# A change to a kernel

A Trainium2 kernel in raw Bass. Each change is traced through the code before it is run; then its result is given, and at the end why.

## The inputs

From the reference program:

~~~python
kernel_name = 'mk_seq_postln_d1_jaxref_r4_444ed0'
_drawn_inputs = setup_inputs
def setup_inputs(seed: int=0):
    np.random.seed(seed)
    _w = jnp.asarray
    def _L0_attn_setup():
        import jax, jax.numpy as jnp
        import numpy as np
        STAGES = 3
        CAUSAL = True
        def sine_positional_encoding(T, D, dtype=jnp.float32):
            pos = jnp.arange(T, dtype=dtype)[:, None]
            i = jnp.arange(D)[None, :]
            angle = pos / jnp.power(jnp.asarray(10000.0, dtype), (2 * (i // 2)).astype(dtype) / D)
            return jnp.where(i % 2 == 0, jnp.sin(angle), jnp.cos(angle))
        key = jax.random.key(seed)
        kX, kWp, kbp, kWf, kbf = jax.random.split(key, 5)
        B, T, D = (4, 1024, 256)
        X = jax.random.normal(kX, (B, T, D), dtype=jnp.float32)
        Wp = jax.random.normal(kWp, (D, (STAGES + 1) * D), dtype=jnp.float32) / np.sqrt(D)
        bp = jnp.zeros(((STAGES + 1) * D,), dtype=jnp.float32)
        Wf = jax.random.normal(kWf, (D, STAGES * D), dtype=jnp.float32) / np.sqrt(D)
        bf = jnp.zeros((STAGES * D,), dtype=jnp.float32)
        return {'X': X, 'Wp': Wp, 'bp': bp, 'Wf': Wf, 'bf': bf}
    _L0_attn_in = _L0_attn_setup()
    def _L0_ffn_setup():
        import jax, jax.numpy as jnp
        import numpy as np
        DIM = 256
        HIDDEN = 768
        SCALE = 1.0 / 127.0
        def _dequant(w_int, dtype):
            return w_int.astype(dtype) * jnp.asarray(SCALE, dtype)
        key = jax.random.key(seed)
        k_x, k_g, k_u, k_d = jax.random.split(key, 4)
        x = jax.random.normal(k_x, (4, 512, DIM), dtype=jnp.float32)
        w_gate = jax.random.randint(k_g, (HIDDEN, DIM), -127, 128, dtype=jnp.int32)
        w_up = jax.random.randint(k_u, (HIDDEN, DIM), -127, 128, dtype=jnp.int32)
        w_down = jax.random.randint(k_d, (DIM, HIDDEN), -127, 128, dtype=jnp.int32)
        return {'x': x, 'w_gate': w_gate, 'w_up': w_up, 'w_down': w_down}
    _L0_ffn_in = _L0_ffn_setup()
    _d = {'L0_attn_X': _L0_attn_in['X'], 'L0_attn_Wp': _L0_attn_in['Wp'], 'L0_attn_bp': _L0_attn_in['bp'], 'L0_attn_Wf': _L0_attn_in['Wf'], 'L0_attn_bf': _L0_attn_in['bf'], 'L0_ffn_w_gate': _L0_ffn_in['w_gate'], 'L0_ffn_w_up': _L0_ffn_in['w_up'], 'L0_ffn_w_down': _L0_ffn_in['w_down']}
    _x0 = _d['L0_attn_X']
    _d['L0_attn_X'] = jax.random.normal(jax.random.fold_in(jax.random.key(seed), 1), (4, 2048, 256), dtype=_x0.dtype)
    del _x0
    return _d
def setup_inputs(seed=0):
    import zlib
    import numpy as np
    out = dict(_drawn_inputs(seed))
    spreads = {'L0_attn_bp': (0.0, 0.1), 'L0_attn_bf': (0.0, 0.1)}
    factors = {}
    for name, (base, spread) in spreads.items():
        noise = np.random.default_rng([zlib.crc32(name.encode()), seed]).standard_normal(out[name].shape)
        drawn = base * np.exp(spread * noise) if base else spread * noise
        out[name] = jnp.asarray(drawn.astype(out[name].dtype))
    for name, factor in factors.items():
        out[name] = (out[name] * factor).astype(out[name].dtype)
    return out
~~~

## The kernel

This version passes the check below. Parts that the changes do not touch are left out, as marked.

~~~python
from contextlib import ExitStack
import numpy as np
import concourse.bass as bass
from concourse import mybir
F32 = mybir.dt.float32
F16 = mybir.dt.float16
I32 = mybir.dt.int32
ALU = mybir.AluOpType
ACT = mybir.ActivationFunctionType
AX_X = mybir.AxisListType.X
P = 128
SEG = (4, 8, 12, 15, 16)
LAG = 2
NB, T, D = 4, 2048, 256
NS = 3
NA = T // P
NG, CG = 4, 64
NSUB, CS = 4, 16
W = NB * CG
SW = NB * CS
PIECES = ((0, SW // 2), (SW // 2, SW)) + tuple((u * SW, (u + 1) * SW) for u in range(1, NSUB))
KT = D // P
NL = 2 * P
HID = 768
HM = HID // P
NTOK = NB * P
EPS = 1e-5
BSC = 2.0 ** -3
XS = 2.0 ** 10
HS = 2.0 ** -2
QS = 1.0 / 127.0
def program(nc, XT, X, WPG, BPG, WF, BFC, BFR, POSR, EF, EI, STEP, SEL, FLIP, ONES, IDENT, WGT, WUT, WDT, OUT):
    fscr = nc.dram_tensor("filter_rows", [NS * D, NL * 2], F16)
    y3scr = nc.dram_tensor("attn_out", [NG, P, NA * W], F32)
    fscr_ap, y3_ap = fscr.ap(), y3scr.ap()
    whole = ExitStack()
    wg = whole.enter_context(nc.sbuf_tensor("wg", [P, KT, HID], F16))
    wu = whole.enter_context(nc.sbuf_tensor("wu", [P, KT, HID], F16))
    wd = whole.enter_context(nc.sbuf_tensor("wd", [P, HM, D], F16))
    w_in = whole.enter_context(nc.semaphore("w_in"))
    w_cast = whole.enter_context(nc.semaphore("w_cast"))
    with ExitStack() as ctx:
        def sb(name, shape, dt=F32):
            return ctx.enter_context(nc.sbuf_tensor(name, shape, dt))
        def sem(name):
            return ctx.enter_context(nc.semaphore(name))
        def psum(name):
            return ctx.enter_context(nc.psum_tensor(name, [P, 512], F32))
        xp = sb("xp", [P, NA, NS + 1, W])
        yh = sb("yh", [P, NA, W], F16)
# ... lines 51 to 53 left out
        ei = sb("ei", [P, 2, T])
        step = sb("step", [P, NA - 1, P // 2], F16)
        sel = sb("sel", [P, NA, P], F16)
        flip = sb("flip", [P, P], F16)
        wf = sb("wf", [P, 2, NS * D])
        wp = sb("wp", [P, KT, NG, (NS + 1) * CG])
        bp = sb("bp", [P, NG, (NS + 1) * CG])
        bfr = sb("bfr", [P, NS * D])
        bfc = sb("bfc", [P, NS * D // P])
        xt = sb("xt", [P, 2, KT, NB, P])
        prod = sb("prod", [P, 2, 2, 2 * W])
        gz = sb("gz", [P, 3, 2, W])
        pv = sb("pv", [P, W])
        pb = sb("pb", [P, W], F16)
        junk = sb("junk", [P, 4, W], F16)
        nrm = sb("nrm", [P, len(SEG)])
        nsum = sb("nsum", [P, 1])
        ebits = sb("ebits", [P, 1], I32)
        scl = sb("scl", [P, 1], I32)
        iscl = sb("iscl", [P, 1], I32)
        ones = sb("ones", [P, P])
        spare = toep[:].rearrange("p u c l -> p (u c l)")
        posr = spare[:, 0:4 * P].bitcast(F32).rearrange("p (h l) -> p h l", h=2)
        ftmp = spare[:, 4 * P:4 * P + 2 * NS * D].bitcast(F32)
        frow = spare[:, 4 * P + 2 * NS * D:4 * P + 2 * NS * D + 6 * 2 * NL].rearrange("p (m l h) -> p m l h", m=6, h=2)
        wi = xp[:, 10:15].rearrange("p a s w -> p (a s w)").bitcast(I32)[:, 0:6 * HID].rearrange("p (q h) -> p q h", q=3)
        bank = [psum(f"bank{i}") for i in range(8)]
        b_state, b_copy, b_pre = bank[4], bank[5:7], bank[7]
        dsum = xp[:, :, 0, :].bitcast(F16).rearrange("p a (u h w) -> p a u h w", u=NSUB, h=2)
        scale = scl[:, 0:1].bitcast(F32)
        unscale = iscl[:, 0:1].bitcast(F32)
        s_const = sem("s_const")
        s_wf = sem("s_wf")
        s_tab = sem("s_tab")
        f_done = sem("f_done")
        f_zero = sem("f_zero")
        f_tmp = sem("f_tmp")
        f_hi = sem("f_hi")
        f_rows = sem("f_rows")
        f_stored = sem("f_stored")
        xt_in = [sem(f"xt_in{k}") for k in range(2)]
        toep_in = [sem(f"toep_in{k}") for k in range(NSUB)]
        proj_done = sem("proj_done")
        proj_used = sem("proj_used")
        nrm_part = sem("nrm_part")
        nrm_ready = sem("nrm_ready")
        norm_done = sem("norm_done")
        ebits_ready = sem("ebits_ready")
        scale_ready = sem("scale_ready")
# ... lines 103 to 116 left out
        gated = sem("gated")
# ... lines 118 to 120 left out
        def _(sp):
            for k in range(4):
                sp.sem_inc(y3_out[k], 16)
            sp.dma_start(wf[:], WF).then_inc(s_wf, 16)
            sp.dma_start(posr[:], POSR).then_inc(s_wf, 16)
            sp.dma_start(bfc[:], BFC).then_inc(s_wf, 16)
            for a in range(2):
                sp.dma_start(xt[:, a], XT[:, :, a]).then_inc(xt_in[a], 16)
            sp.wait_ge(f_rows, 6)
            sp.dma_start(fscr_ap.rearrange("(m p) l -> p m l", p=P),
                         frow[:].rearrange("p m l h -> p m (l h)")).then_inc(f_stored, 16)
            sp.dma_start(wi[:, 0].rearrange("p (k h) -> p k h", k=KT), WGT).then_inc(w_in, 16)
            sp.dma_start(wi[:, 1].rearrange("p (k h) -> p k h", k=KT), WUT).then_inc(w_in, 16)
            sp.dma_start(wi[:, 2].rearrange("p (k h) -> p k h", k=HM), WDT).then_inc(w_in, 16)
            sp.wait_ge(f_stored, 16)
            with sp.Fori(0, NG) as g:
                for a in range(2, NA):
                    sp.wait_ge(proj_done, g * NA + a - 1 + 1)
                    sp.dma_start(xt[:, a % 2], XT[:, :, a]).then_inc(xt_in[a % 2], 16)
                with sp.Fori(0, NS) as i:
                    n = g * NS + i
                    for u in range(NSUB):
                        sp.wait_ge(toep_done, n * NSUB + u + 1)
                        src = bass.AP(tensor=fscr_ap.tensor, offset=(i * D + g * CG + u * CS) * (2 * NL),
                                      ap=[[2, P], [2 * NL, CS], [1, 2 * P]])
                        sp.dma_start(toep[:, u], src).then_inc(toep_in[u], 16)
                for a in range(2):
                    sp.wait_ge(proj_done, g * NA + NA + 1)
                    sp.dma_start(xt[:, a], XT[:, :, a]).then_inc(xt_in[a], 16)
                for q in range(4):
                    sp.wait_ge(gated, g * NS * NA + (NS - 1) * NA + 4 * q + 4 + 1)
                    sp.dma_start(y3_ap[bass.ds(g, 1)].rearrange("o p (a w) -> p (o a) w", w=W)[:, 4 * q:4 * q + 4],
                                 xp[:, 4 * q:4 * q + 4, 0]).then_inc(y3_out[q], 16)
            for q in range(4):
                sp.wait_ge(y3_out[q], (NG + 1) * 16)
            for a in range(2):
                sp.wait_ge(xt_in[a], (NG * NA // 2 + 1) * 16)
        @block.tensor
        def _(pe):
# ... lines 160 to 163 left out
            for m in range(6):
                for h in range(2):
                    mm = pe.matmul(bank[m][:, 0:P], wf[:, h, m * P:(m + 1) * P],
                                   posr[:, h, :], start=(h == 0), stop=(h == 1))
                mm.then_inc(f_done, 1)
            pe.wait_ge(s_const, 48)
            pe.wait_ge(f_tmp, 6)
            with pe.Fori(0, NG) as g:
                for a in range(NA):
                    pair = 2 - 2 * (a % 2)
                    pe.wait_ge(proj_used, g * NA + max(a - 1, 0) + 1)
                    if a == 1:
                        pe.wait_ge(gated, g * NS * NA + 1)
                    pe.wait_ge(xt_in[a % 2], g * (NA // 2 * 16) + (a // 2 + 1) * 16)
                    for b in range(NB):
                        for k in range(KT):
                            mm = pe.matmul(bank[pair + b // 2][:, (b % 2) * W:(b % 2 + 1) * W],
                                           xt[:, a % 2, k, b, :], wp[:, k, bass.ds(g, 1), :],
                                           start=(k == 0), stop=(k == KT - 1))
                    mm.then_inc(proj_done, 1)
                with pe.Fori(0, NS) as i:
                    n = g * NS + i
                    pe.wait_ge(nrm_ready, n + 1)
                    pe.matmul(b_pre[:, 0:1], ones[:], nsum[:], start=True, stop=True).then_inc(norm_done, 1)
                    for u in range(NSUB):
# ... lines 189 to 191 left out
                        for c in range(CS):
                            if c == 0 or (u == 0 and c == CS // 2):
                                piece = u + 2 if u else c // (CS // 2) + 1
                                pe.wait_ge(yh_ready, n * len(PIECES) + piece)
                                pe.wait_ge(yl_ready, n * len(PIECES) + piece)
                            lag = toep[:, u, c, :].rearrange("p (t h) -> p h t", h=2)
                            cols = slice((u * CS + c) * NB, (u * CS + c + 1) * NB)
# ... lines 199 to 201 left out
                            mm = pe.matmul(dst, lag[:, 1], yh[:, :, cols], start=False, stop=True)
                        mm.then_inc(toep_done, 1)
                    pe.wait_ge(s_tab, 96)
                    for k in range(NA + LAG):
                        if k < NA - 1:
                            pe.wait_ge(st_copied, n * (NA - 1) + k + 1)
                            for q, (e, y) in enumerate(((0, yh), (0, yl), (2, yh))):
                                for h in range(2):
                                    mm = pe.matmul(b_state[:, h * W:(h + 1) * W], ef[:, k, e + h, :], y[:, k, :],
                                                   start=(k == 0 and q == 0 and h == 0),
                                                   stop=(k == NA - 2 and q == 2), skip_group_check=True)
                            mm.then_inc(st_done, 1)
                        if k == 0:
                            for a in range(NA - 1):
                                for y in (yh, yl):
                                    mm = pe.matmul(b_pre[0:P // 2, 0:W], step[:, a, :], y[:, a, :],
                                                   start=(a == 0 and y is yh), stop=(a == NA - 2 and y is yl))
                            mm.then_inc(pre_done, 1)
                        if k >= LAG:
                            a = k - LAG
                            dst = bank[a % 2][:, 0:W]
                            if a <= 1:
                                pe.wait_ge(toep_low, n * NSUB + NSUB)
                            else:
                                pe.wait_ge(gated, n * NA + a - 1 + 1)
                            for h in range(2):
                                mm = pe.matmul(dst, flip[:], dsum[:, a, :, h, :],
                                               start=(h == 0), stop=(h == 1 and a == 0))
                            if a >= 1:
                                if a == 1:
                                    pe.wait_ge(pb_ready, n + 1)
                                pe.matmul(dst, sel[0:P // 2, a, :], pb[0:P // 2, :], start=False, stop=False)
                                pe.wait_ge(gz_ready, n * (NA - 1) + a + 1)
                                for h in range(2):
                                    mm = pe.matmul(dst, ei[:, h, a * P:(a + 1) * P], gz[:, (a - 1) % 3, h, :],
                                                   start=False, stop=(h == 1))
                            mm.then_inc(inv_done, 1)
        @block.scalar
        def _(act):
            act.sem_inc(nrm_part, len(SEG))
            act.sem_inc(st_copied, 1)
            act.dma_start(wp[:], WPG).then_inc(s_const, 16)
            act.dma_start(bp[:], BPG.partition_broadcast(P)).then_inc(s_const, 16)
            act.dma_start(ones[:], ONES).then_inc(s_const, 16)
            act.dma_start(bfr[:], BFR.partition_broadcast(P)).then_inc(s_tab, 16)
            act.dma_start(step[:], STEP).then_inc(s_tab, 16)
            act.dma_start(sel[:], SEL).then_inc(s_tab, 16)
            act.dma_start(flip[:], FLIP).then_inc(s_tab, 16)
            act.dma_start(ef[:], EF).then_inc(s_tab, 16)
            act.dma_start(ei[:], EI).then_inc(s_tab, 16)
            for m in range(6):
                act.wait_ge(f_tmp, m + 1)
                act.wait_ge(f_zero, 1)
                nc.scalar.activation(frow[:, m, 0:P, 0], ftmp[:, m * P:(m + 1) * P], ACT.Copy).then_inc(f_hi, 1)
            act.wait_ge(w_in, 48)
            for wt, q in ((wg, 0), (wu, 1), (wd, 2)):
                nc.scalar.activation(wt[:].rearrange("p k h -> p (k h)"), wi[:, q], ACT.Copy).then_inc(w_cast, 1)
            def square(seg, before):
                act.wait_ge(nrm_part, before + len(SEG))
                first, end = (0,) + SEG, SEG
                nc.scalar.activation(junk[:, 0:end[seg] - first[seg]], xp[:, first[seg]:end[seg], 0, :], ACT.Square,
                                     accum_out=nrm[:, seg:seg + 1]).then_inc(nrm_part, 1)
            with act.Fori(0, NG) as g:
                for seg, end in enumerate(SEG):
                    act.wait_ge(proj_used, g * NA + end + 1)
                    square(seg, g * (len(SEG) * (NS + 1)) + seg)
                with act.Fori(0, NS) as i:
                    n = g * NS + i
                    squares = g * (len(SEG) * (NS + 1)) + i * len(SEG) + len(SEG)
                    act.wait_ge(scale_ready, n + 1)
                    for c0, c1 in PIECES:
                        nc.scalar.activation(yh[:, :, c0:c1], xp[:, :, 0, c0:c1], ACT.Copy,
                                             scale=scale).then_inc(yh_ready, 1)
                    for u in range(NSUB):
                        act.wait_ge(toep_done, n * NSUB + u + 1 + NSUB)
                        for h in range(2):
                            cols = slice(h * SW // 2, (h + 1) * SW // 2)
                            last = nc.scalar.activation(
                                dsum[:, :, u, 0, cols].rearrange("p a (c b) -> p c a b", b=NB),
                                bank[2 * (u % 2) + h][:, :].rearrange("p (c a b) -> p c a b", c=8, b=NB), ACT.Copy)
                        last.then_inc(toep_high, 1)
                    for k in range(NA - 1):
                        act.wait_ge(st_done, n * (NA - 1) + k + 1)
                        act.wait_ge(mult_done, n * (NA - 1) + max(k - 1, 0) + 1)
                        nc.scalar.copy(b_copy[k % 2][:, :], b_state[:, :]).then_inc(st_copied, 1)
                        if k == 1:
                            act.wait_ge(pv_ready, n + 1)
                            nc.scalar.activation(pb[0:P // 2, :], pv[0:P // 2, :], ACT.Copy).then_inc(pb_hi, 1)
                        if k in (7, 11):
                            seg = (k - 7) // 4
                            act.wait_ge(gated, n * NA + SEG[seg] + 1)
                            square(seg, squares + seg)
                    for seg in (2, 3, 4):
                        act.wait_ge(gated, n * NA + SEG[seg] + 1)
                        square(seg, squares + seg)
        @block.vector
        def _(dve):
            dve.sem_inc(gated, 1)
            dve.sem_inc(proj_used, 1)
            dve.sem_inc(mult_done, 1)
            nc.vector.memset(frow[:, :, P:NL, :], 0.0).then_inc(f_zero, 1)
            dve.wait_ge(s_wf, 48)
            for m in range(6):
                dve.wait_ge(f_done, m + 1)
                nc.vector.tensor_scalar(ftmp[:, m * P:(m + 1) * P], bank[m][:, 0:P],
                                        bfc[:, m:m + 1], None, ALU.add).then_inc(f_tmp, 1)
            for m in range(6):
                dve.wait_ge(f_hi, m + 1)
                nc.vector.tensor_tensor(frow[:, m, 0:P, 1], ftmp[:, m * P:(m + 1) * P],
                                        frow[:, m, 0:P, 0], ALU.subtract).then_inc(f_rows, 1)
            dve.wait_ge(s_const, 48)
            with dve.Fori(0, NG) as g:
                for a in range(NA):
                    if a % 4 == 0:
                        dve.wait_ge(y3_out[a // 4], g * 16 + 16)
                        dve.wait_ge(nrm_part, g * (len(SEG) * (NS + 1)) + (a // 4 + 1 if a < 12 else len(SEG)))
                    if a == 10:
                        dve.wait_ge(w_cast, 3)
                    dve.wait_ge(proj_done, g * NA + a + 1 + 1)
                    for h in range(2):
                        last = nc.vector.tensor_tensor(
                            xp[:, a].rearrange("p s (c b) -> p (s c) b", b=NB)[:, :, 2 * h:2 * h + 2],
                            bank[2 - 2 * (a % 2) + h][:, :].rearrange("p (b c) -> p c b", b=2),
                            bp[:, bass.ds(g, 1), :].rearrange("p o c -> p (o c)").unsqueeze(2).broadcast_to(
                                [P, (NS + 1) * CG, 2]), ALU.add)
                    last.then_inc(proj_used, 1)
                with dve.Fori(0, NS) as i:
                    n = g * NS + i
                    dve.wait_ge(nrm_part, g * (len(SEG) * (NS + 1)) + i * len(SEG) + 2 * len(SEG))
                    nc.vector.tensor_reduce(nsum[:], nrm[:], AX_X, ALU.add).then_inc(nrm_ready, 1)
                    dve.wait_ge(norm_done, n + 1)
                    nc.vector.tensor_scalar(ebits[:], b_pre[:, 0:1].bitcast(I32), 24, None,
                                            ALU.logical_shift_right).then_inc(ebits_ready, 1)
                    dve.wait_ge(ebits_ready, n + 1)
                    nc.vector.tensor_scalar(scl[:], ebits[:], -float(1 << 23), float(199 << 23), ALU.mult, ALU.add)
# ... lines 337 to 339 left out
                    for q, (c0, c1) in enumerate(PIECES):
                        dve.wait_ge(yh_ready, n * len(PIECES) + q + 1)
                        nc.vector.scalar_tensor_tensor(
                            out=yl[:, :, c0:c1], in0=xp[:, :, 0, c0:c1], scalar=scale,
                            in1=yh[:, :, c0:c1], op0=ALU.mult, op1=ALU.subtract).then_inc(yl_ready, 1)
                    def spread(t, rep):
                        v = t.unsqueeze(1).unsqueeze(3).broadcast_to([P, rep, CG, NB])
                        return v
# ... lines 348 to 357 left out
                    for k in range(NA + LAG):
# ... lines 359 to 367 left out
                        if k == 0:
                            dve.wait_ge(pre_done, n + 1)
                            nc.vector.scalar_tensor_tensor(
                                out=pv[0:P // 2, :].rearrange("p (c b) -> p c b", b=NB),
                                in0=b_pre[0:P // 2, 0:W].rearrange("p (c b) -> p c b", b=NB), scalar=BSC,
                                in1=bfr[0:P // 2, bass.ds(i * D + g * CG, CG)].unsqueeze(2).broadcast_to(
                                    [P // 2, CG, NB]), op0=ALU.mult, op1=ALU.mult).then_inc(pv_ready, 1)
                        if k == 1:
                            dve.wait_ge(pb_hi, n + 1)
                            nc.vector.tensor_tensor(pb[32:64, :], pv[32:64, :], pb[32:64, :],
                                                    ALU.subtract).then_inc(pb_ready, 1)
                        if k >= LAG:
                            a = k - LAG
                            dve.wait_ge(inv_done, n * NA + a + 1 + 1)
                            nc.vector.scalar_tensor_tensor(
                                out=xp[:, a, 0, :], in0=bank[a % 2][:, 0:W], scalar=unscale,
                                in1=xp[:, a, bass.ds(i + 1, 1), :].rearrange("p o w -> p (o w)"),
                                op0=ALU.mult, op1=ALU.mult).then_inc(gated, 1)
        @block.gpsimd
        def _(pool):
            pool.sem_inc(gz_ready, 1)
            with pool.Fori(0, NG) as g:
                with pool.Fori(0, NS) as i:
                    n = g * NS + i
                    for k in range(NA - 1):
                        pool.wait_ge(mult_done, n * (NA - 1) + k + 1 + 1)
                        pool.wait_ge(inv_done, n * NA + max(k - 1, 0) + 1)
                        pa, pbt = prod[:, k % 2, 0], prod[:, k % 2, 1]
                        nc.gpsimd.tensor_tensor(gz[:, k % 3, 0], pa[:, 0:W], pbt[:, W:2 * W], ALU.add)
                        nc.gpsimd.tensor_tensor(gz[:, k % 3, 1], pbt[:, 0:W], pa[:, W:2 * W],
                                                ALU.subtract).then_inc(gz_ready, 1)
    with ExitStack() as ctx:
        def sb(name, shape, dt=F32):
            return ctx.enter_context(nc.sbuf_tensor(name, shape, dt))
        def sem(name):
            return ctx.enter_context(nc.semaphore(name))
        def psum(name):
            return ctx.enter_context(nc.psum_tensor(name, [P, 512], F32))
        ident = sb("ident", [P, P])
        ya = sb("ya", [P, 2, NG, W])
        xr = sb("xr", [P, 2, NB, D])
        x1 = sb("x1", [P, 2, NB, D])
        x1n = sb("x1n", [P, 3, NB, D])
        xh = sb("xh", [P, 2, KT, NTOK], F16)
        xl = sb("xl", [P, 2, KT, NTOK], F16)
        sg = sb("sg", [P, 3, NTOK])
# ... lines 414 to 423 left out
        tick = sb("tick", [P, 1])
        b_t = [psum(f"bt{k}") for k in range(KT)]
        b_g = [psum(f"bg{k}") for k in range(2)]
        b_u = [psum(f"bu{k}") for k in range(2)]
        b_d = [psum(f"bd{k}") for k in range(2)]
        id_in = sem("id_in")
        ya_in = [sem(f"ya_in{k}") for k in range(2)]
        xr_in = [sem(f"xr_in{k}") for k in range(2)]
        x1_ready = sem("x1_ready")
        stats = sem("stats")
        mean_ready = sem("mean_ready")
        var_ready = sem("var_ready")
        rstd = sem("rstd")
# ... lines 437 to 456 left out
        def _(sp):
            for par in range(2):
                sp.sem_inc(out_done[par], 16)
            def load(k, par):
                sp.dma_start(ya[:, par], yview[:, bass.ds(k, 1)].rearrange("p o g w -> p (o g) w")).then_inc(ya_in[par], 16)
                sp.dma_start(xr[:, par], xview[:, bass.ds(k, 1)].rearrange("p o b d -> p (o b) d")).then_inc(xr_in[par], 16)
            load(0, 0)
            load(1, 1)
            for k in range(3):
                sp.wait_ge(x1_ready, k + 1)
                load(k + 2, k % 2)
            def store(k, par):
                sp.wait_ge(oo_ready, k * NB + NB + 1)
                sp.dma_start(oview[:, bass.ds(k, 1)].rearrange("p o b d -> p (o b) d"), oo[:, par]).then_inc(out_done[par], 16)
            with sp.Fori(0, NA // 2 - 3) as kk:
                for par in range(2):
                    k = kk * 2 + par
                    sp.wait_ge(x1_ready, k + 4)
                    load(k + 5, 1 - par)
                    store(k, par)
            for k in range(NA - 6, NA):
                if k + 5 < NA:
                    sp.wait_ge(x1_ready, k + 4)
                    load(k + 5, 1 - k % 2)
                store(k, k % 2)
            sp.wait_ge(out_done[0], (NA // 2 + 1) * 16)
            sp.wait_ge(out_done[1], (NA // 2 + 1) * 16)
        def rounds(fori, body):
            with fori(0, 2) as q:
                for r in range(1, 7):
                    body(q * 6 + r, r % 2, r % 3)
            for k in range(13, NA):
                body(k, k % 2, k % 3)
        def ahead(k, d):
            return not isinstance(k, int) or k + d < NA
        def first(k):
            return isinstance(k, int) and k == 0
        def add_x(eng, r2):
            eng.tensor_tensor(x1[:, r2].rearrange("p b (g c) -> p b g c", g=NG),
                              ya[:, r2].rearrange("p g (c b) -> p b g c", b=NB),
                              xr[:, r2].rearrange("p b (g c) -> p b g c", g=NG), ALU.add).then_inc(x1_ready, 1)
        def count1(k):
            return 3 if first(k) else k * 2 + 2
        def count2(k):
            return k * 2 + 3 if ahead(k, 2) else NA + k
        @block.tensor
        def _(pe):
            def transposes(k, r3):
                pe.wait_ge(x1n_ready, k * NB + NB)
                if not first(k):
                    pe.wait_ge(xl_ready, k * KT)
                for t in range(KT):
                    for b in range(NB):
                        mm = pe.transpose(b_t[t][:, b * P:(b + 1) * P], x1n[:, r3, b, t * P:(t + 1) * P], ident[:])
                    mm.then_inc(tr_done, 1)
            def gate_up(k, r2, m):
                for wt, bk, free, done in ((wg, b_g, sg_ready, g_done), (wu, b_u, hf_ready, u_done)):
                    if m >= 2 or not first(k):
                        pe.wait_ge(free, k * HM + m - 1)
                    for t in range(KT):
                        for y in (xh, xl):
                            mm = pe.matmul(bk[m % 2][:, :], wt[:, t, m * P:(m + 1) * P], y[:, r2, t, :],
                                           start=(t == 0 and y is xh), stop=(t == KT - 1 and y is xl))
                    mm.then_inc(done, 1)
            def down(k, r2):
                pe.wait_ge(hh_ready, k * HM + HM)
                pe.wait_ge(hl_ready, k * HM + HM)
                pe.wait_ge(zz_ready, k * 2 + 1)
                for b in range(NB):
                    for m in range(HM):
                        for h in (hh, hl):
                            mm = pe.matmul(b_d[b // 2][:, (b % 2) * D:(b % 2 + 1) * D],
                                           h[:, r2, m, b * P:(b + 1) * P], wd[:, m, :],
                                           start=(m == 0 and h is hh), stop=(m == HM - 1 and h is hl))
                    if b % 2:
                        mm.then_inc(d_done, 1)
            def step(k, r2, r3):
                pe.wait_ge(xh_ready, k * KT + KT)
                pe.wait_ge(xl_ready, k * KT + KT)
                for m in range(HM):
                    gate_up(k, r2, m)
                    if m == 1:
                        if ahead(k, 1):
                            transposes(k + 1, (r3 + 1) % 3)
                        if not first(k):
                            down(k - 1, 1 - r2)
            pe.wait_ge(id_in, 16)
            transposes(0, 0)
            step(0, 0, 0)
            rounds(pe.Fori, step)
            down(NA - 1, (NA - 1) % 2)
        @block.scalar
        def _(act):
            def split_x(k, par):
                act.wait_ge(tr_done, k * KT + KT)
                for t in range(KT):
                    nc.scalar.activation(xh[:, par, t, :], b_t[t][:, :], ACT.Copy, scale=XS).then_inc(xh_ready, 1)
            def silu(k, m):
                act.wait_ge(g_done, k * HM + m + 1)
                if m >= 3 or not first(k):
                    act.wait_ge(hf_ready, k * HM + m - 2)
                nc.scalar.activation(sg[:, m % 3, :], b_g[m % 2][:, :], ACT.Silu, scale=QS / XS).then_inc(sg_ready, 1)
            def high(k, r2, m):
                act.wait_ge(hf_ready, k * HM + m + 1)
                nc.scalar.activation(hh[:, r2, m, :], hf[:, m % 3, :], ACT.Copy).then_inc(hh_ready, 1)
            def step(k, r2, r3):
                silu(k, 0)
                silu(k, 1)
                high(k, r2, 0)
                if ahead(k, 1):
                    split_x(k + 1, 1 - r2)
                high(k, r2, 1)
                silu(k, 2)
                for m in range(3, HM):
                    silu(k, m)
                    high(k, r2, m - 1)
                high(k, r2, HM - 1)
            act.dma_start(ident[:], IDENT).then_inc(id_in, 16)
            split_x(0, 0)
            step(0, 0, 0)
            rounds(act.Fori, step)
        @block.vector
        def _(dve):
            def row_stats(src, slot, count):
                for b in range(NB):
# ... lines 582 to 588 left out
            def normalise(dst, src, slot, count, done):
                dve.wait_ge(rstd, count)
                for b in range(NB):
                    nc.vector.tensor_scalar(dst[:, b, :], src[:, b, :], mv[:, slot, b, 0:1], rs[:, slot, b:b + 1],
                                            ALU.subtract, ALU.mult).then_inc(done, 1)
            def stats1(k, r2, count):
                dve.wait_ge(x1_ready, k + 1)
                row_stats(x1[:, r2], 0, count)
            def norm1(k, r2, r3, count):
                normalise(x1n[:, r3], x1[:, r2], 0, count, x1n_ready)
            def split_x(k, r2):
                for t in range(KT):
                    dve.wait_ge(xh_ready, k * KT + t + 1)
                    nc.vector.scalar_tensor_tensor(out=xl[:, r2, t, :], in0=b_t[t][:, :], scalar=XS,
                                                   in1=xh[:, r2, t, :], op0=ALU.mult,
                                                   op1=ALU.subtract).then_inc(xl_ready, 1)
            def product(k, m):
                dve.wait_ge(u_done, k * HM + m + 1)
                dve.wait_ge(sg_ready, k * HM + m + 1)
                if m >= 3 or not first(k):
                    dve.wait_ge(hl_ready, k * HM + m - 2)
                nc.vector.scalar_tensor_tensor(out=hf[:, m % 3, :], in0=b_u[m % 2][:, :], scalar=HS * QS / XS,
                                               in1=sg[:, m % 3, :], op0=ALU.mult,
                                               op1=ALU.mult).then_inc(hf_ready, 1)
# ... lines 613 to 620 left out
            def stats2(k, count):
                dve.wait_ge(zz_ready, k * 2 + 2 + 1)
                row_stats(zz, 1, count)
            def norm2(k, r2, free, count):
                dve.wait_ge(out_done[r2], free)
                normalise(oo[:, r2], zz, 1, count, oo_ready)
            def step(k, r2, r3):
                free = 0 if first(k) else ((k - 1 - (1 - r2)) * 8 + 16)
                product(k, 0)
                product(k, 1)
                if ahead(k, 1):
                    split_x(k + 1, 1 - r2)
                if ahead(k, 2):
                    stats1(k + 2, r2, count1(k))
                if not first(k):
                    sum2(k - 1, (r3 + 2) % 3)
                product(k, 2)
                if ahead(k, 2):
                    if not first(k):
                        dve.wait_ge(zz_ready, k * 2 + 1)
                    norm1(k + 2, r2, (r3 + 2) % 3, count1(k))
                product(k, 3)
                if not first(k):
                    stats2(k - 1, count2(k))
                product(k, 4)
                product(k, 5)
                if not first(k):
                    norm2(k - 1, 1 - r2, free, count2(k))
# ... lines 649 to 666 left out
        def _(pool):
            def add(k, r2):
                pool.wait_ge(ya_in[r2], (k - r2) * 8 + 16)
                pool.wait_ge(xr_in[r2], (k - r2) * 8 + 16)
                add_x(nc.gpsimd, r2)
            def root(slot, count):
                pool.wait_ge(mean_ready, count)
                nc.gpsimd.tensor_tensor(rs[:, slot], mv[:, slot, :, 1], epst[:], ALU.add).then_inc(var_ready, 1)
                pool.wait_ge(var_ready, count)
                nc.gpsimd.tensor_tensor(rs[:, slot], rs[:, slot], mhalf[:], ALU.pow).then_inc(rstd, 1)
            def low(k, r2, m):
                pool.wait_ge(hh_ready, k * HM + m + 1)
                nc.gpsimd.tensor_tensor(hl[:, r2, m, :], hf[:, m % 3, :], hh[:, r2, m, :],
                                        ALU.subtract).then_inc(hl_ready, 1)
            def step(k, r2, r3):
                low(k, r2, 0)
                low(k, r2, 1)
                if ahead(k, 2):
                    root(0, count1(k))
                if ahead(k, 3):
                    pool.wait_ge(x1n_ready, k * NB + 2 * NB)
                    add(k + 3, 1 - r2)
                low(k, r2, 2)
                low(k, r2, 3)
                if not first(k):
                    root(1, count2(k))
                low(k, r2, 4)
                low(k, r2, 5)
            pool.wait_ge(const_ready, 1)
            root(0, 1)
            root(0, 2)
            pool.wait_ge(x1n_ready, NB)
            add(2, 0)
            step(0, 0, 0)
            rounds(pool.Fori, step)
            root(1, 2 * NA)
    whole.close()
def tables():
    k = np.arange(P)
    period = np.power(np.float32(10000.0), (2 * k).astype(np.float32) / np.float32(D)).astype(np.float32)
    t = np.arange(T)
    lag_angle = (t[:P, None].astype(np.float32) / period[None, :]).astype(np.float32).astype(np.float64)
    angle = t[:, None].astype(np.float64) / period[None, :].astype(np.float64)
    sin, cos = np.sin(angle), np.cos(angle)
    posr = np.stack([np.sin(lag_angle).T, np.cos(lag_angle).T], 1).astype(np.float32)
    high = [x.astype(np.float16) for x in (cos, sin)]
    low = [(x - h.astype(np.float64)).astype(np.float16) for x, h in zip((cos, sin), high)]
    ef = np.stack(high + low, 0).reshape(4, NA, P, P)[:, :NA - 1].transpose(2, 1, 0, 3)
    ei = np.stack([sin.T, cos.T], 1).astype(np.float32)
    row = np.arange(P)
    step = np.zeros((P, NA - 1, P // 2), np.float16)
    sel = np.zeros((P, NA, P), np.float16)
    for a in range(NA):
        if a < NA - 1:
            step[:, a, (row[:P // 2] % 32 < NA) & (row[:P // 2] % 32 > a)] = 1
        sel[[a, 32 + a], a, :] = 1 / BSC
    flip = (np.eye(P)[::-1]).astype(np.float16)
    return posr[:, :, ::-1], np.ascontiguousarray(ef), ei, step, sel, flip
def kernel(L0_attn_X, L0_attn_Wp, L0_attn_bp, L0_attn_Wf, L0_attn_bf, L0_ffn_w_gate, L0_ffn_w_up, L0_ffn_w_down):
    import concourse.bacc as bacc
    from concourse.bass_utils import run_bass_kernel_spmd
    X = np.asarray(L0_attn_X)
    posr, ef, ei, step, sel, flip = tables()
    def by_group(w):
        return w.reshape(w.shape[:-1] + (NS + 1, NG, CG)).swapaxes(-3, -2).reshape(w.shape[:-1] + (NG, (NS + 1) * CG))
# ... lines 732 to 749 left out
    for name, a in arrays.items():
        ins[f"in_{name}"] = np.ascontiguousarray(a)
        args.append(nc.dram_tensor(f"in_{name}", a.shape, mybir.dt.from_np(a.dtype), kind="ExternalInput").ap())
    args.append(nc.dram_tensor("out_x", [NB, T, D], F32, kind="ExternalOutput").ap())
# ... lines 754 to 757 left out
~~~

## The check

Each version is built for the chip and then run in the instruction-level simulator with its race detector on. The run must end, and the outputs must be finite and agree with the reference within bounds. A version can fail by a data race, a semaphore race, a deadlock, NaN or inf, wrong values, a read of memory that it has not written, or a refusal by the build. The simulator fills memory that was never written with NaN and refuses most reads of bytes that still belong to an earlier tile.

## Change 1, to the kernel above

~~~diff
--- before.py
+++ after.py
@@ -5,15 +5,18 @@
 F32 = mybir.dt.float32
 F16 = mybir.dt.float16
 I32 = mybir.dt.int32
+F32R = mybir.dt.float32r
 ALU = mybir.AluOpType
 ACT = mybir.ActivationFunctionType
 AX_X = mybir.AxisListType.X
 P = 128
 SEG = (4, 8, 12, 15, 16)
+EARLY = 2
 LAG = 2
 NB, T, D = 4, 2048, 256
 NS = 3
 NA = T // P
+SQ = len(SEG) * NS + EARLY
 NG, CG = 4, 64
 NSUB, CS = 4, 16
 W = NB * CG
@@ -33,12 +36,6 @@
     fscr = nc.dram_tensor("filter_rows", [NS * D, NL * 2], F16)
     y3scr = nc.dram_tensor("attn_out", [NG, P, NA * W], F32)
     fscr_ap, y3_ap = fscr.ap(), y3scr.ap()
-    whole = ExitStack()
-    wg = whole.enter_context(nc.sbuf_tensor("wg", [P, KT, HID], F16))
-    wu = whole.enter_context(nc.sbuf_tensor("wu", [P, KT, HID], F16))
-    wd = whole.enter_context(nc.sbuf_tensor("wd", [P, HM, D], F16))
-    w_in = whole.enter_context(nc.semaphore("w_in"))
-    w_cast = whole.enter_context(nc.semaphore("w_cast"))
     with ExitStack() as ctx:
         def sb(name, shape, dt=F32):
             return ctx.enter_context(nc.sbuf_tensor(name, shape, dt))
@@ -57,6 +54,7 @@
         flip = sb("flip", [P, P], F16)
         wf = sb("wf", [P, 2, NS * D])
         wp = sb("wp", [P, KT, NG, (NS + 1) * CG])
+        wps = sb("wps", [P, 2, KT, (NS + 1) * CG], F32R)
         bp = sb("bp", [P, NG, (NS + 1) * CG])
         bfr = sb("bfr", [P, NS * D])
         bfc = sb("bfc", [P, NS * D // P])
@@ -65,7 +63,7 @@
         gz = sb("gz", [P, 3, 2, W])
         pv = sb("pv", [P, W])
         pb = sb("pb", [P, W], F16)
-        junk = sb("junk", [P, 4, W], F16)
+        xs = sb("xs", [P, NB, 2, KT, P], F32R)
         nrm = sb("nrm", [P, len(SEG)])
         nsum = sb("nsum", [P, 1])
         ebits = sb("ebits", [P, 1], I32)
@@ -76,9 +74,9 @@
         posr = spare[:, 0:4 * P].bitcast(F32).rearrange("p (h l) -> p h l", h=2)
         ftmp = spare[:, 4 * P:4 * P + 2 * NS * D].bitcast(F32)
         frow = spare[:, 4 * P + 2 * NS * D:4 * P + 2 * NS * D + 6 * 2 * NL].rearrange("p (m l h) -> p m l h", m=6, h=2)
-        wi = xp[:, 10:15].rearrange("p a s w -> p (a s w)").bitcast(I32)[:, 0:6 * HID].rearrange("p (q h) -> p q h", q=3)
         bank = [psum(f"bank{i}") for i in range(8)]
         b_state, b_copy, b_pre = bank[4], bank[5:7], bank[7]
+        junk = yh[:, 0:4]
         dsum = xp[:, :, 0, :].bitcast(F16).rearrange("p a (u h w) -> p a u h w", u=NSUB, h=2)
         scale = scl[:, 0:1].bitcast(F32)
         unscale = iscl[:, 0:1].bitcast(F32)
@@ -93,6 +91,12 @@
         f_stored = sem("f_stored")
         xt_in = [sem(f"xt_in{k}") for k in range(2)]
         toep_in = [sem(f"toep_in{k}") for k in range(NSUB)]
+        wp_hi = sem("wp_hi")
+        wp_lo = sem("wp_lo")
+        x_hi = sem("x_hi")
+        x_lo = sem("x_lo")
+        x_lo_dve = sem("x_lo_dve")
+        x_used = sem("x_used")
         proj_done = sem("proj_done")
         proj_used = sem("proj_used")
         nrm_part = sem("nrm_part")
@@ -129,13 +133,11 @@
             sp.wait_ge(f_rows, 6)
             sp.dma_start(fscr_ap.rearrange("(m p) l -> p m l", p=P),
                          frow[:].rearrange("p m l h -> p m (l h)")).then_inc(f_stored, 16)
-            sp.dma_start(wi[:, 0].rearrange("p (k h) -> p k h", k=KT), WGT).then_inc(w_in, 16)
-            sp.dma_start(wi[:, 1].rearrange("p (k h) -> p k h", k=KT), WUT).then_inc(w_in, 16)
-            sp.dma_start(wi[:, 2].rearrange("p (k h) -> p k h", k=HM), WDT).then_inc(w_in, 16)
             sp.wait_ge(f_stored, 16)
             with sp.Fori(0, NG) as g:
                 for a in range(2, NA):
-                    sp.wait_ge(proj_done, g * NA + a - 1 + 1)
+                    sp.wait_ge(x_lo, (g * NA + a - 1) * (NB - 1))
+                    sp.wait_ge(x_lo_dve, g * NA + a - 1)
                     sp.dma_start(xt[:, a % 2], XT[:, :, a]).then_inc(xt_in[a % 2], 16)
                 with sp.Fori(0, NS) as i:
                     n = g * NS + i
@@ -145,10 +147,11 @@
                                       ap=[[2, P], [2 * NL, CS], [1, 2 * P]])
                         sp.dma_start(toep[:, u], src).then_inc(toep_in[u], 16)
                 for a in range(2):
-                    sp.wait_ge(proj_done, g * NA + NA + 1)
+                    sp.wait_ge(x_lo, (g * NA + NA) * (NB - 1))
+                    sp.wait_ge(x_lo_dve, g * NA + NA)
                     sp.dma_start(xt[:, a], XT[:, :, a]).then_inc(xt_in[a], 16)
                 for q in range(4):
-                    sp.wait_ge(gated, g * NS * NA + (NS - 1) * NA + 4 * q + 4 + 1)
+                    sp.wait_ge(gated, g * NS * NA + NS * NA + 4 * q + 4 + 1)
                     sp.dma_start(y3_ap[bass.ds(g, 1)].rearrange("o p (a w) -> p (o a) w", w=W)[:, 4 * q:4 * q + 4],
                                  xp[:, 4 * q:4 * q + 4, 0]).then_inc(y3_out[q], 16)
             for q in range(4):
@@ -169,17 +172,24 @@
             pe.wait_ge(s_const, 48)
             pe.wait_ge(f_tmp, 6)
             with pe.Fori(0, NG) as g:
+                pe.wait_ge(wp_lo, g + 1)
                 for a in range(NA):
                     pair = 2 - 2 * (a % 2)
                     pe.wait_ge(proj_used, g * NA + max(a - 1, 0) + 1)
                     if a == 1:
-                        pe.wait_ge(gated, g * NS * NA + 1)
-                    pe.wait_ge(xt_in[a % 2], g * (NA // 2 * 16) + (a // 2 + 1) * 16)
+                        pe.wait_ge(gated, g * NS * NA + NA + 1)
                     for b in range(NB):
+                        if b < NB - 1:
+                            pe.wait_ge(x_lo, (g * NA + a) * (NB - 1) + b + 1)
+                        else:
+                            pe.wait_ge(x_lo_dve, g * NA + a + 1)
                         for k in range(KT):
-                            mm = pe.matmul(bank[pair + b // 2][:, (b % 2) * W:(b % 2 + 1) * W],
-                                           xt[:, a % 2, k, b, :], wp[:, k, bass.ds(g, 1), :],
-                                           start=(k == 0), stop=(k == KT - 1))
+                            for q, (hx, hw) in enumerate(((0, 0), (0, 1), (1, 0))):
+                                mm = pe.matmul(bank[pair + b // 2][:, (b % 2) * W:(b % 2 + 1) * W],
+                                               xs[:, b, hx, k, :], wps[:, hw, k, :],
+                                               start=(k == 0 and q == 0), stop=(k == KT - 1 and q == 2))
+                        if b < NB - 1:
+                            mm.then_inc(x_used, 1)
                     mm.then_inc(proj_done, 1)
                 with pe.Fori(0, NS) as i:
                     n = g * NS + i
@@ -223,7 +233,7 @@
                             if a <= 1:
                                 pe.wait_ge(toep_low, n * NSUB + NSUB)
                             else:
-                                pe.wait_ge(gated, n * NA + a - 1 + 1)
+                                pe.wait_ge(gated, n * NA + NA + a - 1 + 1)
                             for h in range(2):
                                 mm = pe.matmul(dst, flip[:], dsum[:, a, :, h, :],
                                                start=(h == 0), stop=(h == 1 and a == 0))
@@ -253,21 +263,36 @@
                 act.wait_ge(f_tmp, m + 1)
                 act.wait_ge(f_zero, 1)
                 nc.scalar.activation(frow[:, m, 0:P, 0], ftmp[:, m * P:(m + 1) * P], ACT.Copy).then_inc(f_hi, 1)
-            act.wait_ge(w_in, 48)
-            for wt, q in ((wg, 0), (wu, 1), (wd, 2)):
-                nc.scalar.activation(wt[:].rearrange("p k h -> p (k h)"), wi[:, q], ACT.Copy).then_inc(w_cast, 1)
             def square(seg, before):
                 act.wait_ge(nrm_part, before + len(SEG))
                 first, end = (0,) + SEG, SEG
                 nc.scalar.activation(junk[:, 0:end[seg] - first[seg]], xp[:, first[seg]:end[seg], 0, :], ACT.Square,
                                      accum_out=nrm[:, seg:seg + 1]).then_inc(nrm_part, 1)
+            act.wait_ge(s_const, 48)
             with act.Fori(0, NG) as g:
-                for seg, end in enumerate(SEG):
-                    act.wait_ge(proj_used, g * NA + end + 1)
-                    square(seg, g * (len(SEG) * (NS + 1)) + seg)
+                act.wait_ge(proj_done, g * NA + 1)
+                nc.scalar.activation(wps[:, 0], wp[:, :, bass.ds(g, 1), :].rearrange("p k o c -> p k (o c)"),
+                                     ACT.Copy).then_inc(wp_hi, 1)
+                for a in range(NA):
+                    act.wait_ge(xt_in[a % 2], g * (NA // 2 * 16) + (a // 2 + 1) * 16)
+                    for b in range(NB):
+                        if a >= 1:
+                            if b < NB - 1:
+                                act.wait_ge(x_used, (g * NA + a - 1) * (NB - 1) + b + 1)
+                            else:
+                                act.wait_ge(proj_done, g * NA + a + 1)
+                        nc.scalar.activation(xs[:, b, 0], xt[:, a % 2, :, b, :], ACT.Copy).then_inc(x_hi, 1)
+                    if a in (6, 10):
+                        seg = (a - 6) // 4
+                        act.wait_ge(proj_used, g * NA + SEG[seg] + 1)
+                        square(seg, g * SQ + seg)
                 with act.Fori(0, NS) as i:
                     n = g * NS + i
-                    squares = g * (len(SEG) * (NS + 1)) + i * len(SEG) + len(SEG)
+                    squares = g * SQ + i * len(SEG) + EARLY
+                    for seg in range(EARLY, len(SEG)):
+                        act.wait_ge(proj_used, g * NA + SEG[seg] + 1)
+                        act.wait_ge(gated, n * NA + SEG[seg] + 1)
+                        square(seg, squares + seg - EARLY)
                     act.wait_ge(scale_ready, n + 1)
                     for c0, c1 in PIECES:
                         nc.scalar.activation(yh[:, :, c0:c1], xp[:, :, 0, c0:c1], ACT.Copy,
@@ -289,14 +314,11 @@
                             nc.scalar.activation(pb[0:P // 2, :], pv[0:P // 2, :], ACT.Copy).then_inc(pb_hi, 1)
                         if k in (7, 11):
                             seg = (k - 7) // 4
-                            act.wait_ge(gated, n * NA + SEG[seg] + 1)
-                            square(seg, squares + seg)
-                    for seg in (2, 3, 4):
-                        act.wait_ge(gated, n * NA + SEG[seg] + 1)
-                        square(seg, squares + seg)
+                            act.wait_ge(gated, n * NA + NA + SEG[seg] + 1)
+                            square(seg, squares + len(SEG) - EARLY + seg)
         @block.vector
         def _(dve):
-            dve.sem_inc(gated, 1)
+            dve.sem_inc(gated, NA + 1)
             dve.sem_inc(proj_used, 1)
             dve.sem_inc(mult_done, 1)
             nc.vector.memset(frow[:, :, P:NL, :], 0.0).then_inc(f_zero, 1)
@@ -312,11 +334,12 @@
             dve.wait_ge(s_const, 48)
             with dve.Fori(0, NG) as g:
                 for a in range(NA):
+                    dve.wait_ge(x_hi, (g * NA + a) * NB + NB)
+                    nc.vector.tensor_tensor(xs[:, NB - 1, 1], xt[:, a % 2, :, NB - 1, :],
+                                            xs[:, NB - 1, 0].bitcast(F32), ALU.subtract).then_inc(x_lo_dve, 1)
                     if a % 4 == 0:
                         dve.wait_ge(y3_out[a // 4], g * 16 + 16)
-                        dve.wait_ge(nrm_part, g * (len(SEG) * (NS + 1)) + (a // 4 + 1 if a < 12 else len(SEG)))
-                    if a == 10:
-                        dve.wait_ge(w_cast, 3)
+                        dve.wait_ge(nrm_part, g * SQ + len(SEG))
                     dve.wait_ge(proj_done, g * NA + a + 1 + 1)
                     for h in range(2):
                         last = nc.vector.tensor_tensor(
@@ -327,7 +350,7 @@
                     last.then_inc(proj_used, 1)
                 with dve.Fori(0, NS) as i:
                     n = g * NS + i
-                    dve.wait_ge(nrm_part, g * (len(SEG) * (NS + 1)) + i * len(SEG) + 2 * len(SEG))
+                    dve.wait_ge(nrm_part, g * SQ + i * len(SEG) + EARLY + 2 * len(SEG) - EARLY)
                     nc.vector.tensor_reduce(nsum[:], nrm[:], AX_X, ALU.add).then_inc(nrm_ready, 1)
                     dve.wait_ge(norm_done, n + 1)
                     nc.vector.tensor_scalar(ebits[:], b_pre[:, 0:1].bitcast(I32), 24, None,
@@ -387,6 +410,14 @@
         def _(pool):
             pool.sem_inc(gz_ready, 1)
             with pool.Fori(0, NG) as g:
+                pool.wait_ge(wp_hi, g + 1)
+                nc.gpsimd.tensor_tensor(wps[:, 1], wp[:, :, bass.ds(g, 1), :].rearrange("p k o c -> p k (o c)"),
+                                        wps[:, 0].bitcast(F32), ALU.subtract).then_inc(wp_lo, 1)
+                for a in range(NA):
+                    for b in range(NB - 1):
+                        pool.wait_ge(x_hi, (g * NA + a) * NB + b + 1)
+                        nc.gpsimd.tensor_tensor(xs[:, b, 1], xt[:, a % 2, :, b, :], xs[:, b, 0].bitcast(F32),
+                                                ALU.subtract).then_inc(x_lo, 1)
                 with pool.Fori(0, NS) as i:
                     n = g * NS + i
                     for k in range(NA - 1):
@@ -404,6 +435,11 @@
         def psum(name):
             return ctx.enter_context(nc.psum_tensor(name, [P, 512], F32))
         ident = sb("ident", [P, P])
+        wi = sb("wi", [P, 3, 2 * HID], I32)
+        wq = sb("wq", [P, 3, 2 * HID], F16)
+        wg = wq[:, 0].rearrange("p (k h) -> p k h", k=KT)
+        wu = wq[:, 1].rearrange("p (k h) -> p k h", k=KT)
+        wd = wq[:, 2].rearrange("p (k h) -> p k h", k=HM)
         ya = sb("ya", [P, 2, NG, W])
         xr = sb("xr", [P, 2, NB, D])
         x1 = sb("x1", [P, 2, NB, D])
@@ -427,6 +463,8 @@
         b_u = [psum(f"bu{k}") for k in range(2)]
         b_d = [psum(f"bd{k}") for k in range(2)]
         id_in = sem("id_in")
+        w_in = [sem(f"w_in{q}") for q in range(3)]
+        w_cast = sem("w_cast")
         ya_in = [sem(f"ya_in{k}") for k in range(2)]
         xr_in = [sem(f"xr_in{k}") for k in range(2)]
         x1_ready = sem("x1_ready")
@@ -462,6 +500,7 @@
                 sp.dma_start(xr[:, par], xview[:, bass.ds(k, 1)].rearrange("p o b d -> p (o b) d")).then_inc(xr_in[par], 16)
             load(0, 0)
             load(1, 1)
+            sp.dma_start(wi[:, 2].rearrange("p (k h) -> p k h", k=HM), WDT).then_inc(w_in[2], 16)
             for k in range(3):
                 sp.wait_ge(x1_ready, k + 1)
                 load(k + 2, k % 2)
@@ -542,6 +581,7 @@
                             down(k - 1, 1 - r2)
             pe.wait_ge(id_in, 16)
             transposes(0, 0)
+            pe.wait_ge(w_cast, 3)
             step(0, 0, 0)
             rounds(pe.Fori, step)
             down(NA - 1, (NA - 1) % 2)
@@ -572,7 +612,13 @@
                     high(k, r2, m - 1)
                 high(k, r2, HM - 1)
             act.dma_start(ident[:], IDENT).then_inc(id_in, 16)
-            split_x(0, 0)
+            act.dma_start(wi[:, 0].rearrange("p (k h) -> p k h", k=KT), WGT).then_inc(w_in[0], 16)
+            act.dma_start(wi[:, 1].rearrange("p (k h) -> p k h", k=KT), WUT).then_inc(w_in[1], 16)
+            for q in range(3):
+                if q == 1:
+                    split_x(0, 0)
+                act.wait_ge(w_in[q], 16)
+                nc.scalar.activation(wq[:, q], wi[:, q], ACT.Copy).then_inc(w_cast, 1)
             step(0, 0, 0)
             rounds(act.Fori, step)
         @block.vector
@@ -700,7 +746,6 @@
             step(0, 0, 0)
             rounds(pool.Fori, step)
             root(1, 2 * NA)
-    whole.close()
 def tables():
     k = np.arange(P)
     period = np.power(np.float32(10000.0), (2 * k).astype(np.float32) / np.float32(D)).astype(np.float32)
~~~

### Trace

1. The diff in order:
 - Constants: `EARLY = 2`, `SQ = 5*3+2 = 17`, and dtype `F32R`.
 - `wg/wu/wd`, `w_in`, `w_cast` leave the outer scope. `wps` and `xs` (F32R) are added. `junk` becomes `yh[:, 0:4]`. The `wi` view of `xp` goes.
 - New semaphores: `wp_hi, wp_lo, x_hi, x_lo, x_lo_dve, x_used`.
 - SP: the `xt` reload waits change, and the `gated` threshold gains 16.
 - PE: three F32R products replace one fp32 product, and the `gated` thresholds gain 16.
 - ACT: makes the high parts, with two squares inside projection and three at the head of each `i`.
 - DVE: `gated` starts at `NA + 1`; it makes the low part for b=3, and its `nrm_part` waits change.
 - Pool: makes the low parts for `wps` and for b=0..2.
 - Second phase: `wi`, `wq`, three loads, three casts, and a PE wait `w_cast, 3`.

2. Space, first phase, bytes per partition.
 - Growth is 4096 (`wps`) + 8192 (`xs`) − 9216 (weights) − 2048 (`junk`) = +1024.
 - Three declarations are unprinted. Their uses imply `yl` 8192, `toep` 4·16·256·2 = 32768 and `ef` 15·4·128·2 = 15360.
 - `xp` 65536, `yh` 8192 and those three make 130048. `ei` 16384, `step` 1920, `sel` 4096 and `flip` 256 bring 152704. `wf` 6144, `wp` 8192, `bp` 4096 and `bfr` 3072 bring 174208.
 - `xt` 8192, `prod` 8192, `gz` 6144, `pv` 1024, `pb` 512 and `ones` 512 bring 198784. The two new buffers bring 211072.
 - The six small tensors padded to 32 bytes add 192, giving 211264.
 - The Trainium skill's SBUF page gives about 208 KiB usable, 212992 bytes. On the inferred sizes it fits with about 1.7 KiB left.
 - The second phase gains only 18432 over a much smaller set.

3. Who fills `xs` and `wps` before the first read?
 - ACT waits `s_const, 48` and `proj_done, g*NA + 1`, writes `wps[:, 0]`, then increments `wp_hi`. Pool waits `wp_hi, g+1`, writes `wps[:, 1]`, then increments `wp_lo`. PE waits `wp_lo, g+1`.
 - `proj_done` evidently starts at 1, since DVE waits `a + 1 + 1`; the increment itself is in a left-out line. At g=1 ACT needs 17, meaning all 16 tiles of g=0, so PE has finished with the old `wps`.
 - For a tile, ACT waits `xt_in`, writes `xs[:, b, 0]` and increments `x_hi`. Pool waits `(g*NA+a)*4+b+1` for b=0..2, and DVE waits for all four before b=3.
 - PE waits `x_lo` at 1, 2, 3 and `x_lo_dve` at 1 for the first tile. For g=1, a=5 the values are 64, 65, 66 and 22. For the last tile they are 190, 191, 192 and 64. Each follows the matching high part.

4. Is `xs` overwritten while still read?
 - At a=1, ACT waits `x_used` at 1, 2, 3 for b=0..2 and `proj_done >= 2` for b=3: exactly tile 0's pieces.
 - `x_used` rides on the last of six matmuls for that b, so both `xs[:, b, 0]` and `xs[:, b, 1]` are free; the skill's TensorE page states that matmuls complete in program order.
 - Pool and DVE write the low parts only after the new `x_hi`, and PE's own low-part waits put their old reads of the high part before `x_used` or `proj_done`.
 - At a=0 of the next group there is no `x_used` wait, but the group-head `proj_done` wait covers all of it.

5. `xt` reuse.
 - Loading a=2 waits `x_lo >= 3` and `x_lo_dve >= 1`, that is tile 0's low parts. ACT's reads precede these through `x_hi`.
 - For a=15 in g=3 the values are 62·3 = 186 and 62, tile 13 of that group. The end-of-group loads wait for 16 tiles.
 - `xt_in` counts are unchanged: one initial load, then eight per parity per group, never two in flight on one parity.

6. Can projection stall?
 - DVE at a waits for ACT's b=3, which needs PE tile a−1. That tile needs `proj_used` through a−2, already issued by DVE in its iteration a−2. Then DVE evacuates a.
 - ACT's square at a=6 needs `proj_used` for four tiles, and at a=10 for eight. Both depend only on earlier ACT work. No cycle appears.

7. Square counts.
 - `nrm_part` starts at 5. Each group gives 2 early, then (3+2)·3, which is 17 = `SQ`.
 - For g=0, i=0, early squares wait 5 and 6. Segments 2..4 use `before` 2, 3, 4 and wait 7, 8, 9. DVE's reduce waits 0+0+2+10−2 = 10, which is 5+5. At k=7 and k=11 the waits are 10 and 11. At i=1 the reduce waits 15.
 - For g=1 the early square waits 22 = 5+17, and DVE's projection waits the same 22, so all earlier squares have read `xp`. Correct.

8. `gated` with its new start of 17.
 - After n iterations and s tiles it is 17+16n+s. Head squares wait 16n+SEG+1, the previous iteration's tile. The k=7 square waits 16n+16+5, this iteration's four tiles.
 - PE's bank reuse waits 16n+16+a, that is tile a−2. SP waits 48g+53+4q, exactly tile 4q+3 of the third filter. PE at a=1 waits 48g+17, so banks 0 and 1 are drained.
 - At the first filter of a group, `proj_used` covers the freshly projected segments.

9. `junk` now overlies live `yh[:, 0:4]`. Does PE or DVE still need those slots?
 - At k=7 ACT has passed `st_done` for state step 7. PE has by then finished Toeplitz, the prefix matmuls issued at k=0, and states 0..7. Later states read `y[:, k, :]` for k of 8 or more.
 - DVE's read of `yh` for `yl` came before PE's `yl_ready` waits, so it is ordered too.
 - The head and early squares come after `st_done` for k=14. Successive squares are ordered by `nrm_part`, and the real `yh` writes follow `scale_ready`, which follows all five squares. `PIECES` covers columns 0..255, so no junk survives.

10. Operands and numerics.
 - Pool touches only SBUF. DVE's two inputs start in the same partitions. The moving width is 256, one half bank. Two groups in a bank run one after the other, so the second `start` harms no open sum.
 - The three terms hi·hi, hi·lo and lo·hi omit only lo·lo. The low part is subtracted from the stored high part, so it captures whatever rounding the F32R write made. The skill does not say how many bits float32r keeps, so a small numeric risk remains.

11. Second phase.
 - ACT issues two weight loads and SP the third, each with its own semaphore. ACT casts q=0, runs `split_x(0, 0)`, then casts q=1 and q=2. PE issues `transposes(0, 0)` before `w_cast, 3`, so `split_x` is not blocked.
 - SP's third load comes before its `x1_ready` waits. `wg`, `wu` and `wd` index as before, and all reads follow the third cast. The removed `w_cast` wait at a=10 protected the `xp` alias, which no longer exists.

12. Weighing. No hunk leads to a fault on the printed lines. The riskiest access is the square writing into `yh[:, 0:4]`, closed by `act.wait_ge(st_done, n * (NA - 1) + k + 1)` at k=7. Remaining doubt lies in the narrow space margin with inferred sizes and in builder rules for F32R. The forecast is that the version passes.

Verdict before the run: it passes the check (chance of passing: 83 in 100).

### Result

The version passed the check.

## Why change 1 passed

A near version failed with a data race:

~~~text
RaceCondition: Single-core race (core 0)
READ(wp) without proper synchronization with prior op WRITE(wp) that updates s_const to 16, but this READ only waited on s_const >= 0. The prior op is SDMA packets on HWDGE queue of Activation (qActDynamicHW) engines 0,1,2,3,4,5,6,7,8,9,10,11,12,13,14,15 (#0 on engine 0).
Prior Instruction I-1499 : ACT DMACopy out=[dt.float32@wp_set:[[2048, 128], [1, 2048]]] in=[dt.float32@in_WPG_set:[[2048, 128], [1, 2048]]] queue=qActDynamicHW mode=Copy oob_is_err=True cce_op=AluOpType.bypass single_packet=False ant_dge_precooked=True  update:S[s_const]+=16
[cut]
~~~

From that version to this one:

~~~diff
--- before.py
+++ after.py
@@ -269,4 +269,5 @@
                 nc.scalar.activation(junk[:, 0:end[seg] - first[seg]], xp[:, first[seg]:end[seg], 0, :], ACT.Square,
                                      accum_out=nrm[:, seg:seg + 1]).then_inc(nrm_part, 1)
+            act.wait_ge(s_const, 48)
             with act.Fori(0, NG) as g:
                 act.wait_ge(proj_done, g * NA + 1)
~~~

The most breakable place is ACT's first read of `wp`. The change makes ACT a new reader: `nc.scalar.activation(wps[:, 0], wp[:, :, bass.ds(g, 1), :]...`. `wp` is filled by `act.dma_start(wp[:], WPG).then_inc(s_const, 16)`. In the kernel before the change, PE read `wp` and stood behind its own `pe.wait_ge(s_const, 48)`.

At g=0 ACT's other wait, `act.wait_ge(proj_done, g * NA + 1)`, needs only 1. That is likely met by an initial increment in a left-out line, so it orders nothing after the load. The `f_tmp` waits follow from `s_wf` and matmuls, not from `s_const`. The line that holds is `act.wait_ge(s_const, 48)`, all three DMAs at 16 each. Pool's read of `wp` follows through `wp_hi`.

The near version lacks exactly that line. Its message names a READ of `wp` that waited on `s_const >= 0`, against I-1499, the ACT DMACopy into `wp`; the reader is likely the ACT cast.

The deciding rule is from the Trainium skill's DMA page: only the full semaphore count means the data has landed, and issuing from the same engine does not order it. The message agrees.

The trace in hindsight. The forecast was right. Step 3 decided it, naming `s_const, 48` ahead of ACT's read and `wp_hi` ahead of Pool's. Step 12 ranked the square into `yh[:, 0:4]` as riskiest; the near run failed at `wp` instead.

Step 6 is false in "needs `proj_used` through a−2": PE tile a−1 waits for max(a−2, 0) evacuated tiles, so through a−3. For a=5, PE tile 4 waits for 4, the initial 1 plus tiles 0, 1 and 2. The absence of a cycle stands. Step 10 also has one subtraction backwards: the low part is `xt` minus the stored high part, so the stored high part is subtracted from the source, and its conclusion about the rounding stands.

Step 2 rested on inferred sizes for three left-out declarations and on padding to 32 bytes; step 3 inferred the start of `proj_done`. The pass settles that the space, the F32R operands and the numerics satisfy this check, not the chip.

To carry over. When a change gives an engine its first read of a DMA-loaded buffer, check that this engine, or a chain of semaphores reaching it, waits for the load's full count, even where the same engine issued the DMA.
